# Weight conversion and K/Q staging reworked: half the gate/up tiles cast straight into SBUF in the first FFN block, and the half-swapped K copy made at load time

A Trainium2 kernel in raw Bass for eight cores, reviewed for correctness before it was run.

## The reference

~~~python
import numpy as np
import jax
import jax.numpy as jnp
def _softmax(x, axis=-1):
    return jax.nn.softmax(x, axis=axis)
def _gelu(x):
    return jax.nn.gelu(x, approximate=True)
def _silu(x):
    return jax.nn.silu(x)
def _sigmoid(x):
    return jax.nn.sigmoid(x)
def _layernorm(x, axis=-1, eps=1e-5):
    m = jnp.mean(x, axis=axis, keepdims=True)
    v = jnp.var(x, axis=axis, keepdims=True)
    return (x - m) / jnp.sqrt(v + eps)
def _scatter_add(tgt, idx, src, axis=0):
    return tgt.at[idx].add(src)
def _segment_sum(src, seg, n):
    return jax.ops.segment_sum(src, seg, n)
kernel_name = 'mk_sandwich_d1_jaxref_1024_491c61'
def setup_inputs(seed: int = 0):
    np.random.seed(seed)
    _w = jnp.asarray
    def _L0_attn_setup():
        import jax, jax.numpy as jnp
        import numpy as np
        HEADS = 8
        K_SIZE = 64
        key = jax.random.key(seed)
        k1, k2, k3, k4 = jax.random.split(key, 4)
        B, C, D = (4, 2048, 1024)
        return {'x': jax.random.normal(k1, (B, C, D), dtype=jnp.float32), 'Mq': jax.random.normal(k2, (D, HEADS * K_SIZE), dtype=jnp.float32) * 0.02, 'Mk': jax.random.normal(k3, (D, HEADS * K_SIZE), dtype=jnp.float32) * 0.02, 'Mv': jax.random.normal(k4, (D, 1024), dtype=jnp.float32) * 0.02}
    _L0_attn_in = _L0_attn_setup()
    def _L0_ffn_setup():
        import jax, jax.numpy as jnp
        import numpy as np
        DIM = 1024
        HIDDEN = 3072
        SCALE = 1.0 / 127.0
        def _dequant(w_int, dtype):
            return w_int.astype(dtype) * jnp.asarray(SCALE, dtype)
        key = jax.random.key(seed)
        k_x, k_g, k_u, k_d = jax.random.split(key, 4)
        x = jax.random.normal(k_x, (4, 2048, DIM), dtype=jnp.float32)
        w_gate = jax.random.randint(k_g, (HIDDEN, DIM), -127, 128, dtype=jnp.int32)
        w_up = jax.random.randint(k_u, (HIDDEN, DIM), -127, 128, dtype=jnp.int32)
        w_down = jax.random.randint(k_d, (DIM, HIDDEN), -127, 128, dtype=jnp.int32)
        return {'x': x, 'w_gate': w_gate, 'w_up': w_up, 'w_down': w_down}
    _L0_ffn_in = _L0_ffn_setup()
    _d = {
        "L0_attn_x": _L0_attn_in["x"],
        "L0_attn_Mq": _L0_attn_in["Mq"],
        "L0_attn_Mk": _L0_attn_in["Mk"],
        "L0_attn_Mv": _L0_attn_in["Mv"],
        "L0_ffn_w_gate": _L0_ffn_in["w_gate"],
        "L0_ffn_w_up": _L0_ffn_in["w_up"],
        "L0_ffn_w_down": _L0_ffn_in["w_down"],
    }
    _x0 = _d["L0_attn_x"]
    _d["L0_attn_x"] = jax.random.normal(jax.random.fold_in(jax.random.key(seed), 1), (16, 2048, 1024), dtype=_x0.dtype)
    del _x0
    return _d
def reference(L0_attn_x, L0_attn_Mq, L0_attn_Mk, L0_attn_Mv, L0_ffn_w_gate, L0_ffn_w_up, L0_ffn_w_down):
    def _L0_attn_ref(x, Mq, Mk, Mv):
        import jax, jax.numpy as jnp
        import numpy as np
        HEADS = 8
        K_SIZE = 64
        B, C, _ = x.shape
        H, K = (HEADS, K_SIZE)
        V = Mv.shape[1] // H
        q = (x @ Mq).reshape(B, H, C, K)
        k = (x @ Mk).reshape(B, H, C, K)
        v = (x @ Mv).reshape(B, H, C, V)
        scores = jnp.einsum('bhqk,bhck->bhqc', q, k).reshape(B * H, C, C)
        att = jax.nn.softmax(scores / jnp.sqrt(jnp.float32(K)), axis=1)
        att4 = att.reshape(B, C, H, C)
        out = jnp.einsum('bqhc,bhcd->bqhd', att4, v)
        return out.reshape(B, C, H * V)
    def _L0_ffn_ref(x, w_gate, w_up, w_down):
        import jax, jax.numpy as jnp
        import numpy as np
        DIM = 1024
        HIDDEN = 3072
        SCALE = 1.0 / 127.0
        def _dequant(w_int, dtype):
            return w_int.astype(dtype) * jnp.asarray(SCALE, dtype)
        wg = _dequant(w_gate, x.dtype)
        wu = _dequant(w_up, x.dtype)
        wd = _dequant(w_down, x.dtype)
        gate = jnp.einsum('bsd,hd->bsh', x, wg)
        up = jnp.einsum('bsd,hd->bsh', x, wu)
        h = jax.nn.silu(gate) * up
        return jnp.einsum('bsh,dh->bsd', h, wd)
    x = L0_attn_x
    x = x + _layernorm(_L0_attn_ref(_layernorm(x, axis=-1), L0_attn_Mq, L0_attn_Mk, L0_attn_Mv), axis=-1)
    x = x + _layernorm(_L0_ffn_ref(_layernorm(x, axis=-1), L0_ffn_w_gate, L0_ffn_w_up, L0_ffn_w_down), axis=-1)
    return x
~~~

## The kernel before

This version passed the check below.

~~~python
import numpy as np
from contextlib import ExitStack
import concourse.bass as bass
import concourse.mybir as mybir
from concourse.bass_utils import run_bass_kernel_spmd
from concourse.alu_op_type import AluOpType
F32 = mybir.dt.float32
BF16 = mybir.dt.bfloat16
I32 = mybir.dt.int32
AF = mybir.ActivationFunctionType
AL = AluOpType
NB = 2
D = 1024
HID = 3072
NHT = 24
EPS = 1e-5
EPS4 = 1e-5 * (254.0 * 127.0 * 127.0) ** 2
NBLK = 8
NKT = 256
LAG = 2
LEAD = 6.0
QUIET = 5
MM = 0.216
SPACE = 1.6
class Program:
    ENGINES = ("tensor", "scalar", "vector", "gpsimd", "sync")
    def __init__(self, nc, es):
        self.nc, self.es = nc, es
        self.h, self.count = {}, {}
        self.ops = {e: [] for e in self.ENGINES}
        self.now, self.pending, self.order = 0.0, [], 0
        self.beside = lambda share: None
        for e in ("tensor", "scalar", "vector", "gpsimd"):
            self.sem("c_" + e)
    def sem(self, name):
        self.h[name] = self.es.enter_context(self.nc.semaphore(name))
        self.count[name] = 0
        return name
    def put(self, eng, fn, waits, inc=None, amt=1):
        self.ops[eng].append(([w for w in waits if w is not None], fn, inc, amt))
        if inc is None:
            return None
        self.count[inc] += amt
        return (inc, self.count[inc])
    def act(self, fn, *waits):
        return self.put("scalar", fn, waits, "c_scalar")
    def dve(self, fn, *waits):
        return self.put("vector", fn, waits, "c_vector")
    def pool(self, fn, *waits):
        return self.put("gpsimd", fn, waits, "c_gpsimd")
    def mm(self, out, lhsT, rhs, start, stop, waits=(), done=False):
        return self.put(
            "tensor", lambda t: t.matmul(out, lhsT, rhs, start=start, stop=stop),
            waits, "c_tensor" if done else None)
    def dma(self, eng, dst, src, sem, *waits):
        return self.put(eng, lambda e: e.dma_start(dst, src), waits, sem, 16)
    def flip(self, dst, src, sem, *waits):
        return self.put("sync", lambda e: e.dma_start_transpose(dst, src), waits, sem, 16)
    def later(self, delay, fn):
        self.order += 1
        self.pending.append((self.now + delay, self.order, fn))
    def tick(self, cost):
        self.now += cost
        while True:
            due = sorted(p for p in self.pending if p[0] <= self.now)
            if not due:
                return
            self.pending.remove(due[0])
            due[0][2]()
    def spent(self, cost, share):
        self.tick(cost)
        self.beside(share)
    def drain(self):
        while self.pending:
            self.tick(1.0)
    def flush(self):
        with self.nc.Block("main") as block:
            for name in self.ENGINES:
                def body(eng, ops=self.ops[name]):
                    seen = {}
                    for waits, fn, inc, amt in ops:
                        for s, v in waits:
                            if seen.get(s, 0) < v:
                                seen[s] = v
                                eng.wait_ge(self.h[s], v)
                        if fn is None:
                            continue
                        made = fn(eng)
                        if inc is not None:
                            made.then_inc(self.h[inc], amt)
                getattr(block, name)(body)
def build():
    nc = bass.Bass("TRN2", target_bir_lowering=False, dynamic_dma_scratch_size=16384)
    x_hbm = nc.dram_tensor("x", [NB, 2048, D], F32, kind="ExternalInput").ap()
    mq_hbm = nc.dram_tensor("mq", [D, 512], F32, kind="ExternalInput").ap()
    mk_hbm = nc.dram_tensor("mk", [D, 512], F32, kind="ExternalInput").ap()
    mv_hbm = nc.dram_tensor("mv", [D, D], F32, kind="ExternalInput").ap()
    gu_hbm = nc.dram_tensor("gu", [NHT, 128, 2048], I32, kind="ExternalInput").ap()
    wd_hbm = nc.dram_tensor("wd", [NHT, 128, 1024], I32, kind="ExternalInput").ap()
    out_hbm = nc.dram_tensor("out", [NB, 2048, D], F32, kind="ExternalOutput").ap()
    gu_bf = nc.dram_tensor("gu_bf", [NHT, 128, 2048], BF16, kind="Internal").ap()
    qk_d = nc.dram_tensor("qk_d", [16, 128, 3072], BF16, kind="Internal").ap()
    v_d = nc.dram_tensor("v_d", [NB * 16, 128, 1024], BF16, kind="Internal").ap()
    es = ExitStack()
    P = Program(nc, es)
    def sb(name, shape, dt, scope=es):
        return scope.enter_context(nc.sbuf_tensor(name, shape, dt))
    def pt(name, shape, dt):
        return es.enter_context(nc.psum_tensor(name, shape, dt))
    q_xl = [P.sem(f"q_xl{i}") for i in range(4)]
    q_xnT = [P.sem(f"q_xnT{i}") for i in range(8)]
    q_w = [P.sem(f"q_w{i}") for i in range(3)]
    q_qks = [P.sem(f"q_qks{i}") for i in range(NBLK)]
    q_vs = [P.sem(f"q_vs{i}") for i in range(4)]
    q_qk = [P.sem(f"q_qk{i}") for i in range(2)]
    q_v = [P.sem(f"q_v{i}") for i in range(6)]
    q_x1 = [P.sem(f"q_x1{i}") for i in range(8)]
    q_x2T = [P.sem(f"q_x2T{i}") for i in range(8)]
    q_conv = [P.sem(f"q_conv{i}") for i in range(12)]
    q_wgu = [P.sem(f"q_wgu{i}") for i in range(4)]
    q_wd = P.sem("q_wd")
    q_out = [P.sem(f"q_out{i}") for i in range(8)]
    mhalf = sb("mhalf", [128, 2], F32)
    ident = sb("ident", [128, 128], BF16)
    io_p = sb("io_p", [128, 128], F32)
    io_c = sb("io_c", [128, 128], F32)
    bnA = sb("bnA", [128, 48], F32)
    mvA = sb("mvA", [128, 8], F32)
    vfA = sb("vfA", [128, 4], F32)
    rsA = sb("rsA", [128, 4], F32)
    nbA = sb("nbA", [128, 4], F32)
    bnB = sb("bnB", [128, 96], F32)
    mvB = sb("mvB", [128, 16], F32)
    vfB = sb("vfB", [128, 8], F32)
    rsB = sb("rsB", [128, 8], F32)
    nbB = sb("nbB", [128, 8], F32)
    bnC = sb("bnC", [128, 24], F32)
    mvC = sb("mvC", [128, 4], F32)
    vfC = sb("vfC", [128, 2], F32)
    rsC = sb("rsC", [128, 2], F32)
    nbC = sb("nbC", [128, 2], F32)
    accx = sb("accx", [128, 16], F32)
    ssum = sb("ssum", [128, 8], F32)
    rsx = sb("rsx", [128, 8], F32)
    E = [sb(f"E{i}", [128, 2048], BF16) for i in range(4)]
    vt = [sb(f"vt{i}", [128, 1024], BF16) for i in range(6)]
    qk = [sb(f"qk{i}", [128, 3072], BF16) for i in range(2)]
    x1 = [sb(f"x1_{i}", [128, 1024], F32) for i in range(8)]
    y2 = [sb(f"y2_{i}", [128, 1024], F32) for i in range(2)]
    x2 = [sb(f"x2_{i}", [128, 1024], BF16) for i in range(2)]
    x2T = [sb(f"x2T{i}", [128, 8 * 512], BF16) for i in range(2)]
    ramp = ExitStack()
    xl = [sb(f"xl{i}", [128, 1024], F32, ramp) for i in range(4)]
    xn = [sb(f"xn{i}", [128, 1024], BF16, ramp) for i in range(4)]
    wq = sb("wq", [128, 8 * 512], BF16, ramp)
    wk = sb("wk", [128, 8 * 512], BF16, ramp)
    wv = sb("wv", [128, 8 * 1024], BF16, ramp)
    xnT = [sb(f"xnT{i}", [128, 8 * 512], BF16, ramp) for i in range(2)]
    vst = [sb(f"vst{i}", [128, 2048], BF16, ramp) for i in range(4)]
    qst = [sb(f"qst{i}", [128, 2048], BF16, ramp) for i in range(2)]
    kst = [sb(f"kst{i}", [128, 2048], BF16, ramp) for i in range(2)]
    ramp.close()
    wgu = [sb(f"wgu{i}", [128, 2048], BF16) for i in range(4)]
    th = [sb(f"th{i}", [128, 512], F32) for i in range(2)]
    hT = sb("hT", [128, NHT * 512], BF16)
    wd = sb("wd_sb", [128, NHT * 1024], BF16)
    y4 = [sb(f"y4_{i}", [128, 1024], F32) for i in range(2)]
    Op = [pt(f"Op{i}", [128, 1024], F32) for i in range(2)]
    early = ExitStack()
    tp = [early.enter_context(nc.psum_tensor(f"tp{i}", [128, 1024], BF16)) for i in range(2)]
    early.close()
    Sp = pt("Sp", [128, 1024], F32)
    F = [pt(f"F{i}", [128, 512], F32) for i in range(2)]
    const_done = P.dve(lambda v: v.memset(mhalf[:, :], -0.5))
    P.pool(lambda g: g.iota(io_p[:, :], pattern=[[0, 128]], base=0, channel_multiplier=1,
                            allow_small_or_imprecise_dtypes=True))
    io_done = P.pool(lambda g: g.iota(io_c[:, :], pattern=[[1, 128]], base=0, channel_multiplier=0,
                                      allow_small_or_imprecise_dtypes=True))
    ident_done = P.dve(lambda v: v.tensor_tensor(ident[:, :], io_p[:, :], io_c[:, :], AL.is_equal), io_done)
    def ln_stats(src, bn, mv, vf, rs, s, eps, *waits):
        P.dve(lambda v: v.bn_stats(bn[:, 12 * s:12 * s + 6], src[:, 0:512]), *waits)
        t = P.dve(lambda v: v.bn_stats(bn[:, 12 * s + 6:12 * s + 12], src[:, 512:1024]))
        t = P.dve(lambda v: v.bn_aggr(mv[:, 2 * s:2 * s + 2], bn[:, 12 * s:12 * s + 12]), t)
        t = P.dve(lambda v: v.tensor_scalar(
            vf[:, s:s + 1], mv[:, 2 * s + 1:2 * s + 2], eps, None, AL.add), t)
        return P.pool(lambda g: g.tensor_tensor(
            rs[:, s:s + 1], vf[:, s:s + 1], mhalf[:, 0:1], AL.pow), t, const_done)
    def ln_apply(dst, src, mv, rs, s, *waits):
        return P.dve(lambda v: v.tensor_scalar(
            dst[:, :], src[:, :], mv[:, 2 * s:2 * s + 1], rs[:, s:s + 1],
            AL.subtract, AL.mult), *waits)
    def ln_shift(mv, rs, nb, s, ready):
        return P.pool(lambda g: g.tensor_scalar(
            nb[:, s:s + 1], mv[:, 2 * s:2 * s + 1], rs[:, s:s + 1], -1.0, AL.mult, AL.mult), ready)
    def ln_scale(dst, y, rs, nb, s, *waits):
        return P.act(lambda a: a.activation(dst[:, :], y[:, :], AF.Identity, bias=nb[:, s:s + 1],
                                            scale=rs[:, s:s + 1]), *waits)
    def add_tile(xt, y, *waits):
        return P.dve(lambda v: v.tensor_tensor(xt[:, :], xt[:, :], y[:, :], AL.add), *waits)
    xl_tok, xl_free, xn_tok, xn_read, xnT_tok, tp_free, proj_done = {}, {}, {}, {}, {}, {}, {}
    def load_x(T, *waits):
        xl_tok[T] = P.dma("sync", xl[T % 4][:, :],
                          x_hbm[T // 16, 128 * (T % 16):128 * (T % 16 + 1), :],
                          q_xl[T % 4], *waits)
    def ln1(T):
        s, blk, j = T % 4, T // 4, T % 4
        ready = ln_stats(xl[s], bnA, mvA, vfA, rsA, s, EPS, xl_tok[T])
        busy = xn_read[T - 4] if T >= 4 else None
        if blk < 5:
            ready = ln_shift(mvA, rsA, nbA, s, ready)
        def finish():
            if blk < 5:
                t = xn_tok[T] = ln_scale(xn[s], xl[s], rsA, nbA, s, ready, busy)
            else:
                t = ln_apply(xn[s], xl[s], mvA, rsA, s, ready, busy)
                xn_read[T] = xnT_tok[T] = P.flip(xnT_part(T), xn[s][:, :], q_xnT[4 * (blk % 2) + j],
                                                 t, proj_done[blk - 2])
            xl_free[T] = t
            if T + 4 < 32:
                load_x(T + 4, t, w_tok[0])
        P.later(2.2, finish)
    def xnT_part(T):
        return bass.AP(xnT[T // 4 % 2], 128 * (T % 4), [[4096, 128], [512, 8], [1, 128]])
    def turn(T):
        bank, dst = tp[T % 2], xnT_part(T)
        for dt in range(8):
            first = [xn_tok[T], tp_free.get(T - 2), ident_done] if dt == 0 else ()
            done = P.put("tensor", lambda e, dt=dt: e.transpose(
                bank[:, 128 * dt:128 * (dt + 1)], xn[T % 4][:, 128 * dt:128 * (dt + 1)],
                ident[:, :]), first, "c_tensor" if dt == 7 else None)
        xn_read[T] = done
        over = proj_done[T // 4 - 2] if T >= 8 else None
        if T in (2, 3):
            t = P.dve(lambda v: v.tensor_copy(dst, bank[:, :]), done, over)
        else:
            t = P.act(lambda a: a.copy(dst, bank[:, :]), done, over)
        xnT_tok[T] = tp_free[T] = t
    evac_n = [0]
    def evac(dst, bank, done, *waits):
        evac_n[0] += 1
        if evac_n[0] % 2:
            return P.dve(lambda v: v.tensor_copy(dst, bank), done, *waits)
        return P.act(lambda a: a.copy(dst, bank), done, *waits)
    bank_free = {}
    qk_stored, v_stored = {}, {}
    def proj_units(blk, banks):
        par = blk % 2
        xT = xnT[par]
        qk_ev, v_ev = {}, {}
        turn = [0]
        def bank():
            turn[0] += 1
            return banks[turn[0] % len(banks)]
        def group(lhs, rhs, ready):
            name, ap = bank()
            done = None
            for dt in range(8):
                first = [bank_free.get(name), *ready] if dt == 0 else ()
                done = P.mm(ap, lhs(dt), rhs(dt), dt == 0, dt == 7, first, done=dt == 7)
                if dt == 3:
                    P.spent(4 * MM, 0.5)
            return name, ap, done
        def qk_unit(which, i):
            w, st = (wq, qst[par]) if which == 0 else (wk, kst[par])
            ready = [w_tok[which], *(xnT_tok[4 * blk + j] for j in range(4))]
            name, ap, done = group(lambda dt: w[:, 512 * dt + 128 * i:512 * dt + 128 * (i + 1)],
                                   lambda dt: xT[:, 512 * dt:512 * (dt + 1)], ready)
            dst = bass.AP(st, 256 * i, [[2048, 128], [1024, 2], [1, 256]])
            prev = [qk_stored[blk - 2]] if blk >= 2 else []
            qk_ev[i] = bank_free[name] = evac(dst, ap, done, *prev)
            if i == 3:
                ev = [qk_ev[n] for n in range(4)]
                row = 2 * blk * 128 * 3072
                if which == 0:
                    P.dma("sync", bass.AP(qk_d.tensor, row, [[3072, 128], [128 * 3072, 2], [1, 1024]]),
                          bass.AP(st, 0, [[2048, 128], [1024, 2], [1, 1024]]), q_qks[blk], *ev)
                    return
                P.dma("sync", bass.AP(qk_d.tensor, row + 1024,
                                      [[3072, 128], [128 * 3072, 2], [1, 1024]]),
                      bass.AP(st, 0, [[2048, 128], [1024, 2], [1, 1024]]), q_qks[blk], *ev)
                for half in range(2):
                    qk_stored[blk] = P.dma(
                        "sync", bass.AP(qk_d.tensor, row + 2048 + 64 * half * 3072,
                                        [[3072, 64], [128 * 3072, 2], [1, 1024]]),
                        bass.AP(st, 64 * (1 - half) * 2048, [[2048, 64], [1024, 2], [1, 1024]]),
                        q_qks[blk], *ev)
        def v_unit(j, c2):
            ready = [w_tok[2], xnT_tok[4 * blk + j]]
            name, ap, done = group(lambda dt: xT[:, 512 * dt + 128 * j:512 * dt + 128 * (j + 1)],
                                   lambda dt: wv[:, 1024 * dt + 512 * c2:1024 * dt + 512 * (c2 + 1)],
                                   ready)
            if j == 3 and c2 == 1:
                proj_done[blk] = done
            half, hh = j % 2, j // 2
            st = vst[2 * par + half]
            dst = bass.AP(st, 1024 * c2 + 128 * hh, [[2048, 128], [256, 4], [1, 128]])
            v_ev[j, c2] = bank_free[name] = evac(dst, ap, done, v_stored.get((blk - 2, half)))
            if hh == 1 and c2 == 1:
                b, k4 = blk // 4, blk % 4
                v_stored[blk, half] = P.dma(
                    "sync", bass.AP(v_d.tensor, (16 * b + half) * 131072 + 256 * k4,
                                    [[1024, 128], [2 * 131072, 8], [1, 256]]),
                    bass.AP(st, 0, [[2048, 128], [256, 8], [1, 256]]), q_vs[2 * par + half],
                    *(v_ev[half + 2 * a, c] for a in range(2) for c in range(2)))
        units = [lambda w=w, i=i: qk_unit(w, i) for w in range(2) for i in range(4)]
        units += [lambda j=j, c=c: v_unit(j, c) for j in range(4) for c in range(2)]
        return units
    qk_tok, v_tok, exp_tok, vs_tok, av_tok = {}, {}, {}, {}, {}
    s_done, op_free, x1_tok, x1_out = {}, {}, {}, {}
    x2T_tok, s_at = {}, [0.0]
    def load_qk(G):
        qk_tok[G] = P.dma("sync", qk[G % 2][:, :], qk_d[G, :, :], q_qk[G % 2],
                          qk_stored[G // 2], s_done.get(16 * (G - 2) + 15))
    def load_v(K):
        b, t = K // 128, K % 16
        stored = [v_stored[4 * b + 2 + p, h] for p in range(2) for h in range(2)]
        v_tok[K] = P.dma("sync", vt[K % 6][:, :], v_d[16 * b + t, :, :], q_v[K % 6],
                         *stored, av_tok.get(K - 6))
    def load_x1(n):
        x1_tok[n] = P.dma("sync", x1[n % 8][:, :],
                          x_hbm[n // 16, 128 * (n % 16):128 * (n % 16 + 1), :], q_x1[n % 8],
                          x1_out[n - 8] if n >= 8 else None)
    def s_unit(K, c):
        G, t = K // 16, K % 16
        s_at[0] = P.now
        if c == 0 and t == 0 and G + 1 < 16:
            load_qk(G + 1)
        buf = qk[G % 2]
        m, half = t // 2, t % 2
        own, other = (1024, 2048) if m % 2 == 0 else (2048, 1024)
        col = 256 * (m // 2) + 128 * half
        free = exp_tok.get((K, 0)) if c else exp_tok.get((K - 1, 1))
        P.mm(Sp[:, 0:512], buf[0:64, own + col:own + col + 128],
             buf[0:64, 512 * c:512 * (c + 1)], True, True, [free, qk_tok[G]] + s_first)
        s_first.clear()
        done = P.mm(Sp[:, 512:1024], buf[64:128, other + col:other + col + 128],
                    buf[64:128, 512 * c:512 * (c + 1)], True, True, done=True)
        if c:
            s_done[K] = done
        e, a = E[K % 4], 2 * (K % 8) + c
        exp_tok[K, c] = P.act(
            lambda s: s.activation(e[:, 1024 * c:1024 * (c + 1)], Sp[:, :], AF.Exp, scale=0.125,
                                   accum_out=accx[:, a:a + 1]), done, av_tok.get(K - 4))
        if c:
            P.later(1.5, lambda: v_scale(K))
    def v_scale(K):
        s, v_ = K % 8, vt[K % 6]
        t = P.dve(lambda v: v.tensor_tensor(ssum[:, s:s + 1], accx[:, 2 * s:2 * s + 1],
                                            accx[:, 2 * s + 1:2 * s + 2], AL.add), exp_tok[K, 1])
        t = P.dve(lambda v: v.reciprocal(rsx[:, s:s + 1], ssum[:, s:s + 1]), t)
        vs_tok[K] = P.dve(lambda v: v.tensor_scalar(v_[:, :], v_[:, :], rsx[:, s:s + 1], None,
                                                    AL.mult), t, v_tok[K])
    def av_unit(K, part):
        G, t = K // 16, K % 16
        e, v_ = E[K % 4], vt[K % 6]
        for h in range(4 * part, 4 * part + 4):
            i, odd = h // 2, h % 2
            col = 1024 * (i // 2) + 512 * odd + 256 * (i % 2)
            for d in range(2):
                waits = []
                if h % 4 == 0 and d == 0:
                    waits = [vs_tok[K]] + (op_free.get((G - 1, part), []) if t == 0 else [])
                end = h % 4 == 3 and d == 1
                tok = P.mm(Op[d][:, 128 * h:128 * (h + 1)], e[:, col + 128 * d:col + 128 * (d + 1)],
                           v_[:, 128 * h:128 * (h + 1)], t == 0 and h % 4 == 0,
                           t == 15 and h % 4 == 3, waits, done=end)
        if t == 11 and part == 0:
            load_x1(2 * G)
            load_x1(2 * G + 1)
        if t == 15:
            unload(G, part, tok)
        if part == 1:
            av_tok[K] = tok
            if K + 6 < NKT:
                load_v(K + 6)
            if t == 15:
                ln2(G)
    def unload(G, c, done):
        lo, hi = 512 * c, 512 * (c + 1)
        busy = ln2_done.get(G - 1, [None, None])
        t0 = P.act(lambda a: a.copy(y2[0][:, lo:hi], Op[0][:, lo:hi]), done, busy[0])
        t1 = P.dve(lambda v: v.tensor_copy(y2[1][:, lo:hi], Op[1][:, lo:hi]), done, busy[1])
        op_free[G, c] = [t0, t1]
    def ln2(G):
        blk, a = G // 2, 2 * (G % 2)
        ready, shift, x1_done = {}, {}, {}
        def stats():
            for d in range(2):
                s = a + d
                ready[d] = ln_stats(y2[d], bnB, mvB, vfB, rsB, s, EPS, op_free[G, 0][d], op_free[G, 1][d])
                shift[d] = ln_shift(mvB, rsB, nbB, s, ready[d])
        def scale(d):
            t = ln_scale(y2[d], y2[d], rsB, nbB, a + d, shift[d])
            P.later(1.2, lambda: residual(d, t))
        def residual(d, t):
            n = 2 * G + d
            x1_done[d] = add_tile(x1[n % 8], y2[d], t, x1_tok[n])
            if d:
                ln2_done[G] = [x1_done[0], x1_done[1]]
                P.later(0.5, stats3)
        def stats3():
            for d in range(2):
                ready[d] = ln_stats(x1[(2 * G + d) % 8], bnB, mvB, vfB, rsB, 4 + a + d, EPS, x1_done[d])
            P.later(3.0, flip)
        def flip():
            for d in range(2):
                n, jj = 2 * G + d, 2 * (G % 2) + d
                t = ln_apply(x2[d], x1[n % 8], mvB, rsB, 4 + a + d, ready[d], x2T_tok.get(n - 2))
                dst = bass.AP(x2T[blk % 2], 128 * jj, [[4096, 128], [512, 8], [1, 128]])
                x2T_tok[n] = P.flip(dst, x2[d][:, :], q_x2T[4 * (blk % 2) + jj], t, up_done.get(blk - 2))
        P.later(1.5, stats)
        P.later(5.0, lambda: scale(0))
        P.later(7.0, lambda: scale(1))
    ln2_done, up_done = {}, {}
    wgu_tok, wgu_read, th_read, gu_free, ln4_done = {}, {}, {}, {}, {}
    def load_wgu(i):
        ht = i % NHT
        wgu_tok[i] = P.dma("sync", wgu[i % 4][:, :], gu_bf[ht, :, :], q_wgu[i % 4],
                           conv_tok[ht // 2], wgu_read.get(i - 4), *(xl_idle if i < 4 else ()))
    def gate_unit(n, ht):
        i = NHT * n + ht
        w, xT = wgu[i % 4], x2T[n % 2]
        for dt in range(8):
            first = [wgu_tok[i], bank_free.get("F0"),
                     *(x2T_tok[4 * n + j] for j in range(4))] if dt == 0 else ()
            done = P.mm(F[0][:, :], w[:, 128 * dt:128 * (dt + 1)], xT[:, 512 * dt:512 * (dt + 1)],
                        dt == 0, dt == 7, first, done=dt == 7)
            if dt == 3:
                P.spent(4 * MM, 0.5)
        t_ = th[i % 2]
        tanh = P.act(lambda s: s.activation(t_[:, :], F[0][:, :], AF.Tanh, scale=1.0 / 254.0),
                     done, th_read.get(i - 2), *(th_idle if i < 2 else ()))
        def finish():
            bank_free["F0"] = gated[i] = P.dve(lambda v: v.scalar_tensor_tensor(
                t_[:, :], t_[:, :], 1.0, F[0][:, :], AL.add, AL.mult), tanh)
        P.later(0.7, finish)
    gated = {}
    def up_unit(n, ht):
        i = NHT * n + ht
        w, xT, t_ = wgu[i % 4], x2T[n % 2], th[i % 2]
        for dt in range(8):
            first = [bank_free.get("F1")] if dt == 0 else ()
            done = P.mm(F[1][:, :], w[:, 1024 + 128 * dt:1024 + 128 * (dt + 1)],
                        xT[:, 512 * dt:512 * (dt + 1)], dt == 0, dt == 7, first, done=dt == 7)
            if dt == 3:
                P.spent(4 * MM, 0.5)
        wgu_read[i] = done
        if ht == NHT - 1:
            up_done[n] = done
        if i + 4 < NHT * NBLK:
            load_wgu(i + 4)
        dst = hT[:, 512 * ht:512 * (ht + 1)]
        bank_free["F1"] = th_read[i] = h_done[i] = P.dve(
            lambda v: v.tensor_tensor(dst, t_[:, :], F[1][:, :], AL.mult), done, gated[i],
            *(hT_idle if i < NHT else ()))
    h_done = {}
    def down_unit(n, j, part):
        half = part // 2
        for ht in range(12 * (part % 2), 12 * (part % 2) + 12):
            first = []
            if ht == 0:
                first = [bank_free[f"F{half}"], h_done[NHT * n + NHT - 2], *wd_tok]
            elif ht == NHT - 1:
                first = [h_done[NHT * n + NHT - 1]]
            tok = P.mm(F[half][:, :], hT[:, 512 * ht + 128 * j:512 * ht + 128 * (j + 1)],
                       wd[:, 1024 * ht + 512 * half:1024 * ht + 512 * (half + 1)],
                       ht == 0, ht == NHT - 1, first, done=ht == NHT - 1)
            if ht % 12 == 5:
                P.spent(6 * MM, 0.5)
        if part % 2:
            half_out(n, j, half, tok)
    def half_out(n, j, half, done):
        m = 4 * n + j
        y, s = y4[m % 2], m % 2
        busy, lo = ln4_done.get(m - 2), 512 * half
        if half == 0:
            t = P.act(lambda a: a.copy(y[:, 0:512], F[0][:, :]), done, busy)
        else:
            t = P.dve(lambda v: v.tensor_copy(y[:, 512:1024], F[1][:, :]), done, busy)
        bank_free[f"F{half}"] = t
        def stats():
            o = 12 * s + 6 * half
            b = P.dve(lambda v: v.bn_stats(bnC[:, o:o + 6], y[:, lo:lo + 512]), t)
            if half:
                b = P.dve(lambda v: v.bn_aggr(mvC[:, 2 * s:2 * s + 2], bnC[:, 12 * s:12 * s + 12]), b)
                b = P.dve(lambda v: v.tensor_scalar(
                    vfC[:, s:s + 1], mvC[:, 2 * s + 1:2 * s + 2], EPS4, None, AL.add), b)
                b = P.pool(lambda g: g.tensor_tensor(
                    rsC[:, s:s + 1], vfC[:, s:s + 1], mhalf[:, 0:1], AL.pow), b, const_done)
                b = ln_shift(mvC, rsC, nbC, s, b)
                P.later(2.5, lambda: scale(b))
        def scale(ready):
            t = ln_scale(y, y, rsC, nbC, s, ready)
            P.later(1.2, lambda: residual(t))
        def residual(t):
            ln4_done[m] = add_tile(x1[m % 8], y, t)
            P.later(1.0, store)
        def store():
            x1_out[m] = P.dma("sync", out_hbm[m // 16, 128 * (m % 16):128 * (m % 16 + 1), :],
                              x1[m % 8][:, :], q_out[m % 8], ln4_done[m])
        P.later(0.8, stats)
    side = [("s", K, c) for K in range(LAG) for c in range(2)]
    for K in range(NKT):
        for c in range(2):
            if K + LAG < NKT:
                side.append(("s", K + LAG, c))
            side.append(("av", K, c))
    side_at = [0]
    def run_side(upto):
        while side_at[0] < min(upto, len(side)):
            kind, K, c = side[side_at[0]]
            if kind == "s" and P.now - s_at[0] < SPACE and upto - side_at[0] < 6:
                return
            (s_unit if kind == "s" else av_unit)(K, c)
            side_at[0] += 1
            P.tick(0.42 if kind == "s" else 0.45)
    w_tok, conv_tok, wd_tok, s_first = {}, {}, [], []
    for T in range(4):
        load_x(T)
    def load_w(which, w, src, cols, *waits):
        w_tok[which] = P.dma("gpsimd", bass.AP(w, 0, [[8 * cols, 128], [cols, 8], [1, cols]]),
                             bass.AP(src.tensor, 0, [[cols, 128], [128 * cols, 8], [1, cols]]),
                             q_w[which], *waits)
    load_w(0, wq, mq_hbm, 512, xl_tok[0])
    for T in range(4):
        ln1(T)
        P.tick(1.75)
    load_w(1, wk, mk_hbm, 512)
    load_w(2, wv, mv_hbm, 1024)
    for T in range(4):
        P.tick(1.0)
        turn(T)
    def convert(c, *waits):
        conv_tok[c] = P.dma("gpsimd", gu_bf[2 * c:2 * c + 2, :, :], gu_hbm[2 * c:2 * c + 2, :, :],
                            q_conv[c], *waits)
    wide = [(f"O{i}", Op[i // 2][:, 512 * (i % 2):512 * (i % 2 + 1)]) for i in range(4)]
    narrow = [(f"F{i}", F[i][:, :]) for i in range(2)]
    u0, u1 = proj_units(0, wide), proj_units(1, wide)
    first = u0[0:8] + u1[0:8] + u0[8:16] + u1[8:16]
    rest = [u for blk in (2, 3) for u in proj_units(blk, wide)]
    norm_at = {0: 4, 1: 5, 2: 6, 3: 7, 13: 8, 14: 9, 15: 10, 16: 11,
               25: 12, 26: 13, 27: 14, 28: 15, 34: 16, 36: 17, 38: 18, 40: 19}
    turn_at = {24: 8, 25: 9, 26: 10, 27: 11, 33: 12, 34: 13, 35: 14, 36: 15, 49: 16, 51: 17, 53: 18, 55: 19}
    early_conv = {22: 0, 30: 1, 40: 2, 50: 3}
    later_conv = {(4, 12): 4, (5, 6): 5, (6, 0): 6, (6, 6): 7, (6, 12): 8, (7, 2): 9}
    for u, unit in enumerate(first + rest):
        if u == 8:
            for T in range(4, 8):
                turn(T)
        if u in turn_at:
            turn(turn_at[u])
        if u in norm_at:
            ln1(norm_at[u])
        unit()
        if u in early_conv:
            convert(early_conv[u], ("c_tensor", P.count["c_tensor"]))
        P.tick(4 * MM)
    for c in range(2):
        op_free[-1, c] = [bank_free[f"O{c}"], bank_free[f"O{2 + c}"]]
    s_first += [tp_free[18], tp_free[19]]
    load_qk(0)
    for K in range(6):
        load_v(K)
    main = [0.0]
    def beside_proj(share):
        main[0] += share
        if main[0] > QUIET:
            run_side(int(4 * (32 + LEAD) * (main[0] - QUIET) / (64 - QUIET)))
    P.beside = beside_proj
    for blk in range(4, 8):
        for u, unit in enumerate(proj_units(blk, narrow)):
            if u % 3 == 0 and u < 12 and blk < 7:
                ln1(4 * (blk + 1) + u // 3)
            unit()
            if (blk, u) in later_conv:
                convert(later_conv[blk, u], ("c_tensor", P.count["c_tensor"]))
            if blk == 7 and u == 4:
                xl_idle = [xl_free[T] for T in range(28, 32)]
                for i in range(4):
                    load_wgu(i)
            P.spent(4 * MM, 0.5)
    th_idle = [xn_read[T] for T in range(28, 32)]
    hT_idle = [proj_done[7]]
    ramp_idle = [proj_done[7], qk_stored[6], qk_stored[7], *(v_stored[b, h] for b in (6, 7) for h in range(2))]
    def load_wd(c, *waits):
        src = bass.AP(wd_hbm.tensor, 2 * c * 131072, [[1024, 128], [131072, 2], [1, 1024]])
        dst = bass.AP(wd, 2 * c * 1024, [[NHT * 1024, 128], [1024, 2], [1, 1024]])
        wd_tok[:] = [P.dma("gpsimd", dst, src, q_wd, *ramp_idle, *waits)]
    first_block = {2: lambda *w: convert(10, *w), 5: lambda *w: convert(11, *w)}
    for c in range(12):
        first_block[7 + 4 * c // 3] = lambda *w, c=c: load_wd(c, *w)
    UNITS = 2 * NHT + 16
    main = [0.0]
    def beside_ffn(share):
        main[0] += share
        run_side(int(4 * (32 * (1 + main[0] / UNITS) + LEAD)))
    P.beside = beside_ffn
    for n in range(NBLK):
        for ht in range(NHT):
            for unit in (gate_unit, up_unit):
                unit(n, ht)
                P.spent(4 * MM, 0.5)
            if n == 0 and ht in first_block:
                first_block[ht](("c_tensor", P.count["c_tensor"]))
        for j in range(4):
            for part in range(4):
                down_unit(n, j, part)
                P.spent(6 * MM, 0.5)
    P.drain()
    for i in range(8):
        P.put("sync", None, [(q_out[i], P.count[q_out[i]])])
    P.flush()
    es.close()
    return nc
_CACHE = {}
def kernel(L0_attn_x, L0_attn_Mq, L0_attn_Mk, L0_attn_Mv,
           L0_ffn_w_gate, L0_ffn_w_up, L0_ffn_w_down):
    x = np.ascontiguousarray(np.asarray(L0_attn_x, dtype=np.float32))
    mq = np.ascontiguousarray(np.asarray(L0_attn_Mq, dtype=np.float32))
    mk = np.ascontiguousarray(np.asarray(L0_attn_Mk, dtype=np.float32))
    mv = np.ascontiguousarray(np.asarray(L0_attn_Mv, dtype=np.float32))
    wg = np.asarray(L0_ffn_w_gate, dtype=np.int32).reshape(NHT, 128, 8, 128)
    wu = np.asarray(L0_ffn_w_up, dtype=np.int32).reshape(NHT, 128, 8, 128)
    gu = np.ascontiguousarray(np.stack([wg, wu], axis=1).transpose(0, 4, 1, 3, 2)).reshape(NHT, 128, 2048)
    wd = np.asarray(L0_ffn_w_down, dtype=np.int32).reshape(D, NHT, 128)
    wd = np.ascontiguousarray(wd.transpose(1, 2, 0))
    if "nc" not in _CACHE:
        _CACHE["nc"] = build()
    nc = _CACHE["nc"]
    in_maps = []
    for c in range(8):
        in_maps.append({
            "x": x[NB * c:NB * (c + 1)],
            "mq": mq, "mk": mk, "mv": mv, "gu": gu, "wd": wd,
        })
    res = run_bass_kernel_spmd(nc, in_maps, core_ids=list(range(8)))
    return np.concatenate([r["out"] for r in res.results], axis=0)
~~~

## The change

The change cuts DRAM traffic around the projection phase. `qk_d` now holds only Q and K, and the copy of K with its partition halves exchanged is produced by two small DMAs in `load_qk`. Only the first `CONV` = 12 gate/up tiles are pre-converted to bf16 in DRAM. The other twelve are cast from int32 directly into the `wgu` ring during the first FFN block, and `keep_wgu` writes each one back to `gu_bf` so that later blocks can load bf16.

~~~diff
--- before.py
+++ after.py
@@ -21,8 +21,9 @@
 LEAD = 6.0
 QUIET = 5
 MM = 0.216
 SPACE = 1.6
+CONV = 12
 class Program:
     ENGINES = ("tensor", "scalar", "vector", "gpsimd", "sync")
     def __init__(self, nc, es):
         self.nc, self.es = nc, es
@@ -98,9 +99,9 @@
     gu_hbm = nc.dram_tensor("gu", [NHT, 128, 2048], I32, kind="ExternalInput").ap()
     wd_hbm = nc.dram_tensor("wd", [NHT, 128, 1024], I32, kind="ExternalInput").ap()
     out_hbm = nc.dram_tensor("out", [NB, 2048, D], F32, kind="ExternalOutput").ap()
     gu_bf = nc.dram_tensor("gu_bf", [NHT, 128, 2048], BF16, kind="Internal").ap()
-    qk_d = nc.dram_tensor("qk_d", [16, 128, 3072], BF16, kind="Internal").ap()
+    qk_d = nc.dram_tensor("qk_d", [16, 128, 2048], BF16, kind="Internal").ap()
     v_d = nc.dram_tensor("v_d", [NB * 16, 128, 1024], BF16, kind="Internal").ap()
     es = ExitStack()
     P = Program(nc, es)
     def sb(name, shape, dt, scope=es):
@@ -115,10 +116,12 @@
     q_qk = [P.sem(f"q_qk{i}") for i in range(2)]
     q_v = [P.sem(f"q_v{i}") for i in range(6)]
     q_x1 = [P.sem(f"q_x1{i}") for i in range(8)]
     q_x2T = [P.sem(f"q_x2T{i}") for i in range(8)]
-    q_conv = [P.sem(f"q_conv{i}") for i in range(12)]
+    q_conv = [P.sem(f"q_conv{i}") for i in range(6)]
+    q_keep = [P.sem(f"q_keep{i}") for i in range(NHT)]
     q_wgu = [P.sem(f"q_wgu{i}") for i in range(4)]
+    q_wgc = [P.sem(f"q_wgc{i}") for i in range(4)]
     q_wd = P.sem("q_wd")
     q_out = [P.sem(f"q_out{i}") for i in range(8)]
     mhalf = sb("mhalf", [128, 2], F32)
     ident = sb("ident", [128, 128], BF16)
@@ -269,22 +272,12 @@
             prev = [qk_stored[blk - 2]] if blk >= 2 else []
             qk_ev[i] = bank_free[name] = evac(dst, ap, done, *prev)
             if i == 3:
                 ev = [qk_ev[n] for n in range(4)]
-                row = 2 * blk * 128 * 3072
-                if which == 0:
-                    P.dma("sync", bass.AP(qk_d.tensor, row, [[3072, 128], [128 * 3072, 2], [1, 1024]]),
-                          bass.AP(st, 0, [[2048, 128], [1024, 2], [1, 1024]]), q_qks[blk], *ev)
-                    return
-                P.dma("sync", bass.AP(qk_d.tensor, row + 1024,
-                                      [[3072, 128], [128 * 3072, 2], [1, 1024]]),
-                      bass.AP(st, 0, [[2048, 128], [1024, 2], [1, 1024]]), q_qks[blk], *ev)
-                for half in range(2):
-                    qk_stored[blk] = P.dma(
-                        "sync", bass.AP(qk_d.tensor, row + 2048 + 64 * half * 3072,
-                                        [[3072, 64], [128 * 3072, 2], [1, 1024]]),
-                        bass.AP(st, 64 * (1 - half) * 2048, [[2048, 64], [1024, 2], [1, 1024]]),
-                        q_qks[blk], *ev)
+                row = 2 * blk * 128 * 2048 + 1024 * which
+                qk_stored[blk] = P.dma(
+                    "sync", bass.AP(qk_d.tensor, row, [[2048, 128], [128 * 2048, 2], [1, 1024]]),
+                    bass.AP(st, 0, [[2048, 128], [1024, 2], [1, 1024]]), q_qks[blk], *ev)
         def v_unit(j, c2):
             ready = [w_tok[2], xnT_tok[4 * blk + j]]
             name, ap, done = group(lambda dt: xT[:, 512 * dt + 128 * j:512 * dt + 128 * (j + 1)],
                                    lambda dt: wv[:, 1024 * dt + 512 * c2:1024 * dt + 512 * (c2 + 1)],
@@ -308,10 +301,13 @@
     qk_tok, v_tok, exp_tok, vs_tok, av_tok = {}, {}, {}, {}, {}
     s_done, op_free, x1_tok, x1_out = {}, {}, {}, {}
     x2T_tok, s_at = {}, [0.0]
     def load_qk(G):
-        qk_tok[G] = P.dma("sync", qk[G % 2][:, :], qk_d[G, :, :], q_qk[G % 2],
-                          qk_stored[G // 2], s_done.get(16 * (G - 2) + 15))
+        buf, ready = qk[G % 2], [qk_stored[G // 2], s_done.get(16 * (G - 2) + 15)]
+        P.dma("sync", buf[:, 0:2048], qk_d[G, :, :], q_qk[G % 2], *ready)
+        for lo in (0, 64):
+            qk_tok[G] = P.dma("sync", buf[lo:lo + 64, 2048:3072], qk_d[G, 64 - lo:128 - lo, 1024:2048],
+                              q_qk[G % 2], *ready)
     def load_v(K):
         b, t = K // 128, K % 16
         stored = [v_stored[4 * b + 2 + p, h] for p in range(2) for h in range(2)]
         v_tok[K] = P.dma("sync", vt[K % 6][:, :], v_d[16 * b + t, :, :], q_v[K % 6],
@@ -414,10 +410,16 @@
     ln2_done, up_done = {}, {}
     wgu_tok, wgu_read, th_read, gu_free, ln4_done = {}, {}, {}, {}, {}
     def load_wgu(i):
         ht = i % NHT
+        if i < NHT and ht >= CONV:
+            wgu_tok[i] = P.dma("gpsimd", wgu[i % 4][:, :], gu_hbm[ht, :, :], q_wgc[i % 4], wgu_read[i - 4])
+            return
+        spill = [conv_tok[i - 4]] if CONV <= i - 4 < NHT else []
         wgu_tok[i] = P.dma("sync", wgu[i % 4][:, :], gu_bf[ht, :, :], q_wgu[i % 4],
-                           conv_tok[ht // 2], wgu_read.get(i - 4), *(xl_idle if i < 4 else ()))
+                           conv_tok[ht], wgu_read.get(i - 4), *spill, *(xl_idle if i < 4 else ()))
+    def keep_wgu(i):
+        conv_tok[i] = P.dma("sync", gu_bf[i, :, :], wgu[i % 4][:, :], q_keep[i], wgu_tok[i])
     def gate_unit(n, ht):
         i = NHT * n + ht
         w, xT = wgu[i % 4], x2T[n % 2]
         for dt in range(8):
@@ -429,8 +431,10 @@
                 P.spent(4 * MM, 0.5)
         t_ = th[i % 2]
         tanh = P.act(lambda s: s.activation(t_[:, :], F[0][:, :], AF.Tanh, scale=1.0 / 254.0),
                      done, th_read.get(i - 2), *(th_idle if i < 2 else ()))
+        if CONV <= i < NHT:
+            keep_wgu(i)
         def finish():
             bank_free["F0"] = gated[i] = P.dve(lambda v: v.scalar_tensor_tensor(
                 t_[:, :], t_[:, :], 1.0, F[0][:, :], AL.add, AL.mult), tanh)
         P.later(0.7, finish)
@@ -530,20 +534,20 @@
     for T in range(4):
         P.tick(1.0)
         turn(T)
     def convert(c, *waits):
-        conv_tok[c] = P.dma("gpsimd", gu_bf[2 * c:2 * c + 2, :, :], gu_hbm[2 * c:2 * c + 2, :, :],
-                            q_conv[c], *waits)
+        conv_tok[2 * c] = conv_tok[2 * c + 1] = P.dma(
+            "gpsimd", gu_bf[2 * c:2 * c + 2, :, :], gu_hbm[2 * c:2 * c + 2, :, :], q_conv[c], *waits)
     wide = [(f"O{i}", Op[i // 2][:, 512 * (i % 2):512 * (i % 2 + 1)]) for i in range(4)]
     narrow = [(f"F{i}", F[i][:, :]) for i in range(2)]
     u0, u1 = proj_units(0, wide), proj_units(1, wide)
     first = u0[0:8] + u1[0:8] + u0[8:16] + u1[8:16]
     rest = [u for blk in (2, 3) for u in proj_units(blk, wide)]
     norm_at = {0: 4, 1: 5, 2: 6, 3: 7, 13: 8, 14: 9, 15: 10, 16: 11,
                25: 12, 26: 13, 27: 14, 28: 15, 34: 16, 36: 17, 38: 18, 40: 19}
     turn_at = {24: 8, 25: 9, 26: 10, 27: 11, 33: 12, 34: 13, 35: 14, 36: 15, 49: 16, 51: 17, 53: 18, 55: 19}
-    early_conv = {22: 0, 30: 1, 40: 2, 50: 3}
-    later_conv = {(4, 12): 4, (5, 6): 5, (6, 0): 6, (6, 6): 7, (6, 12): 8, (7, 2): 9}
+    early_conv = {22: 0, 34: 1, 46: 2}
+    later_conv = {(4, 14): 3, (5, 12): 4, (6, 10): 5}
     for u, unit in enumerate(first + rest):
         if u == 8:
             for T in range(4, 8):
                 turn(T)
@@ -585,9 +589,9 @@
     def load_wd(c, *waits):
         src = bass.AP(wd_hbm.tensor, 2 * c * 131072, [[1024, 128], [131072, 2], [1, 1024]])
         dst = bass.AP(wd, 2 * c * 1024, [[NHT * 1024, 128], [1024, 2], [1, 1024]])
         wd_tok[:] = [P.dma("gpsimd", dst, src, q_wd, *ramp_idle, *waits)]
-    first_block = {2: lambda *w: convert(10, *w), 5: lambda *w: convert(11, *w)}
+    first_block = {}
     for c in range(12):
         first_block[7 + 4 * c // 3] = lambda *w, c=c: load_wd(c, *w)
     UNITS = 2 * NHT + 16
     main = [0.0]
~~~

## The check

The check is the build for the chip, then a run in the instruction-level simulator with its race detector on. The run must end, and the outputs must be finite and agree with the reference within bounds. The ways it can end:

A. it passes
B. a data race: two accesses to the same memory (SBUF, PSUM or DRAM) that nothing orders, a PSUM bank conflict among them
C. a semaphore race: a wait that different increments can meet, or an increment or clear that is not ordered with a wait and can change what the wait sees
D. deadlock or hang: instructions wait on each other for ever, whether the build finds the cycle, the simulator stops, or the run times out
E. NaN or inf turns up in an output or on the way
F. wrong values: finite, but they differ from the reference by more than the check allows
G. a read of memory that was never written or still holds another tile's data, or an access out of bounds
H. the build refuses the kernel: no space, an operand or instruction that the hardware rules do not allow, or a check of the builder such as low-precision accumulation
I. the chip stops the program with an error

## The review, before the run

**Q/K store.** `row = 2 * blk * 128 * 2048 + 1024 * which` with steps `[2048,128],[128*2048,2],[1,1024]` writes `qk_d[2blk+g, p, 1024*which+c]`. This fits the new shape. Two DMAs raise `q_qks[blk]` to 32. `qk_stored[blk]` briefly holds the value 16 after `which == 0`. The old code set it only after `which == 1` and still built, and the emission clock is unchanged, so every reader still picks up the final token, 32. Safe.

**Q/K load.** Rows 0–63 of columns 2048:3072 come from DRAM rows 64–127, and rows 64–127 come from rows 0–63. This is the same exchange as before. Three DMAs add 48 per trip, so `qk_tok[G]` is 48·(G//2+1). The loads for G+2 wait for `s_done` of G's last tile, and TensorE reached that only after seeing G's full 48. The three destinations are disjoint. Safe.

**Converted tiles 0–11.** `convert(0..5)` fills `conv_tok[0..11]`. All six calls are emitted before `load_wgu(0..3)` at block 7, unit 4. Safe.

**Reload from `gu_bf`.** In block 1, tiles 12–23 wait for `conv_tok[ht]`, which is now a `q_keep` token at 16. Each `q_keep` semaphore is used once. The DRAM read-after-write is ordered.

**Tokens and deadlock.** `q_wgu[s]` and `q_wgc[s]` are separate semaphores and each token carries its own name. There are about 102 semaphores, under the 256 on the core, of which some are reserved. Every wait names a value already emitted, so the in-order queues cannot form a cycle. The int32-to-bf16 cast is issued from gpsimd, as `load_wd` already does.

**The `wgu` ring (least trust).** A slot holding tile i in 12..23 now has two kinds of reader:
- TensorE, in `gate_unit` and `up_unit`, ending at `wgu_read[i]`.
- The sync-queue store `conv_tok[i] = P.dma("sync", gu_bf[i, :, :], wgu[i % 4][:, :], q_keep[i], wgu_tok[i])`.

The next writer of the slot must wait for both.

For i = 24..27 it does. The bf16 path adds `spill = [conv_tok[i - 4]] if CONV <= i - 4 < NHT else []`, which covers tiles 20..23.

For i = 16..23 it does not. These take the early branch: `P.dma("gpsimd", wgu[i % 4][:, :], gu_hbm[ht, :, :], q_wgc[i % 4], wgu_read[i - 4])` followed by `return`. The `spill` line lies after that return.

Take slot 0:
1. `load_wgu(12)` fills `wgu[0]` and raises `q_wgc0` to 16.
2. `gate_unit(0, 12)` emits `keep_wgu(12)`, a sync DMA reading `wgu[0]` and raising `q_keep12` on completion.
3. `up_unit(0, 12)` emits `load_wgu(16)`, a gpsimd DMA writing `wgu[0]`, waiting only for the c_tensor value of up tile 12.

The plain indirect order would be something gpsimd waits on that depends on `q_keep12`. Only sync ever waits on `q_keep` (tiles 24 and later). TensorE, VectorE and ScalarE never do, so along that route the c_tensor value carries nothing about the store. The store may also sit behind other waits in sync's queue. The Trainium skill's page "DMA: Bandwidth & Descriptors" says that nothing orders DMAs short of a completion semaphore.

This leaves eight unordered read/write pairs, stores 12..19 against loads 16..23. If a load overtakes its store, `gu_bf[12]` receives parts of tile 16 and blocks 1–7 use wrong weights. The store usually has several microseconds, so values may well survive in the simulator. A detector that works from ordering reports the pair regardless. Adding `conv_tok[i - 4]` to the early branch for i ≥ 16 would close it.

**Other areas.** PSUM use, numerics and the overlay of `wgu` on `xl` (`xl_idle` for i < 4) are untouched by the change.

Chances: A 8%, B 86%, C 1%, D 1%, E 0.5%, F 2%, G 0.5%, H 1%, I 0%.

Forecast: B

## The result

The version failed with a data race.

~~~text
RaceCondition: Single-core race (core 0)
WRITE(wgu0) without proper synchronization with prior op READ(wgu0) that updates q_keep12 to 16, but this WRITE only waited on q_keep12 >= 0. Both are SDMA packets (numbered per (queue, engine) ring, over the whole run, in the order their producers registered them): prior is packets on HWDGE queue of SP (qSPDynamicHW) engines 0,1,2,3,4,5,6,7,8,9,10,11,12,13,14,15 (#168 on engine 0); current is packets on SWDGE queue 0 (qPoolDynamic) engines 0,1,2,3,4,5,6,7,8,9,10,11,12,13,14,15 (#17 on engine 0): different DMA queues, and nothing but a waited semaphore orders packets across queues. Remedy: wai [cut]
Prior Instruction I-19488 :  SP DMACopy out=[dt.bfloat16@gu_bf_set+3145728:[[2048, 128], [1, 2048]]] in=[dt.bfloat16@wgu0_set:[[2048, 128], [1, 2048]]] queue=qSPDynamicHW mode=Copy oob_is_err=True cce_op=AluOpType.bypass single_packet=False ant_dge_precooked=True  update:S[q_keep12]+=16
Current Instruction I-18796 :  PL DMACopy out=[dt.bfloat16@wgu0_set:[[2048, 128], [1, 2048]]] in=[dt.int32@gu_set+4194304:[[2048, 128], [1, 2048]]] queue=qPoolDynamic mode=Copy oob_is_err=True cce_op=AluOpType.bypass single_packet=False ant_dge_precooked=False  update:S[q_wgc0]+=16
~~~

## The repair

A later version passed the same check. Against the failing version:

~~~diff
--- before.py
+++ after.py
@@ -411,12 +411,13 @@
     wgu_tok, wgu_read, th_read, gu_free, ln4_done = {}, {}, {}, {}, {}
     def load_wgu(i):
         ht = i % NHT
-        if i < NHT and ht >= CONV:
-            wgu_tok[i] = P.dma("gpsimd", wgu[i % 4][:, :], gu_hbm[ht, :, :], q_wgc[i % 4], wgu_read[i - 4])
-            return
         spill = [conv_tok[i - 4]] if CONV <= i - 4 < NHT else []
-        wgu_tok[i] = P.dma("sync", wgu[i % 4][:, :], gu_bf[ht, :, :], q_wgu[i % 4],
-                           conv_tok[ht], wgu_read.get(i - 4), *spill, *(xl_idle if i < 4 else ()))
+        if CONV <= i < NHT:
+            wgu_tok[i] = P.dma("gpsimd", wgu[i % 4][:, :], gu_hbm[ht, :, :], q_wgc[i % 4],
+                               wgu_read[i - 4], *spill)
+        else:
+            wgu_tok[i] = P.dma("sync", wgu[i % 4][:, :], gu_bf[ht, :, :], q_wgu[i % 4],
+                               conv_tok[ht], wgu_read.get(i - 4), *spill, *(xl_idle if i < 4 else ()))
     def keep_wgu(i):
         conv_tok[i] = P.dma("sync", gu_bf[i, :, :], wgu[i % 4][:, :], q_keep[i], wgu_tok[i])
     def gate_unit(n, ht):
~~~

## Why

**The fault.** In the first FFN block each `wgu` slot holding one of tiles 12 to 23 has two readers on unrelated queues. TensorE reads it in `gate_unit` and `up_unit`, and `wgu_read[i]` marks the end of that. The new store also reads it: `conv_tok[i] = P.dma("sync", gu_bf[i, :, :], wgu[i % 4][:, :], q_keep[i], wgu_tok[i])`. The next writer of the slot must wait for both.

The early branch of `load_wgu` waits for one only:

`wgu_tok[i] = P.dma("gpsimd", wgu[i % 4][:, :], gu_hbm[ht, :, :], q_wgc[i % 4], wgu_read[i - 4])`

It then returns. The line `spill = [conv_tok[i - 4]] if CONV <= i - 4 < NHT else []`, which names the store's token, stands after that return. It therefore serves only i = 24 to 27 and covers stores 20 to 23. Stores 12 to 19 are left unordered against loads 16 to 23.

**How the message comes about.** One gate/up tile is 128 × 2048 = 262144 elements.
- The prior read writes `gu_bf_set+3145728`. 3145728 / 262144 = 12, so it is `keep_wgu(12)`, emitted by `gate_unit(0, 12)`.
- The current write reads `gu_set+4194304`. 4194304 / 262144 = 16, so it is `load_wgu(16)`, emitted by `up_unit(0, 12)` through `load_wgu(i + 4)`.
- Both use slot 12 % 4 = 16 % 4 = 0, hence `wgu0`.

The write waits only for the matmul count after up tile 12. Nothing that this count depends on waits for `q_keep12`, so the tool reports that the write "only waited on q_keep12 >= 0". One transfer is on SP's hardware queue and the other on the gpsimd software queue, so no queue order stands in for the wait.

**The repair.** Two edits remove the fault. The `spill` line moves above the branch, and `*spill` joins the waits of the gpsimd DMA.
- For i = 12 to 15 the list is empty, since tiles 8 to 11 have no store.
- For i = 16 to 23 it is `[conv_tok[12]]` to `[conv_tok[19]]`. Each of these is a `q_keep` token at 16, which means the store has completed.

The token exists when it is looked up, because `gate_unit` calls `keep_wgu(i)` before `up_unit` calls `load_wgu(i + 4)`. The new wait closes no cycle: the store's own wait is for `wgu_tok[i]`, the slot's previous load, which is earlier in gpsimd's order, and whatever stands ahead of the store in sync's queue waits for values emitted before the new load. The cure is real, since the overwrite now cannot begin before the store has read the slot. The repaired version passed the same check.

The rest of that diff is form. `CONV <= i < NHT` is the same condition as `i < NHT and ht >= CONV`, and the `else` replaces the early `return`. The sync load keeps the waits it had. The `qk_d` reshaping, the three-DMA `load_qk` and the new conversion schedule are untouched by the repair and passed with it.

**Not settled.** The run shows one pair. The other seven (stores 13 to 19 against loads 17 to 23) follow from the same line by reading. The message names the store as the prior operation, but no run shows which transfer would move its bytes first on a chip, or whether any value was wrong.

## On a chip

It could do harm. The Trainium skill's page "DMA: Bandwidth & Descriptors" says that only a waited completion semaphore orders DMAs, so a cast load that overtakes a delayed store would leave parts of tile 16 in `gu_bf[12]`, and by the code blocks 1 to 7 would then compute with wrong weights. How often the store would lose is not shown; by the kernel's own `MM = 0.216` at least sixteen matmuls, some 3.5 µs, lie between the filling of the slot and the overwrite, and any delay behind other waits in sync's queue eats into that time.

## The review in hindsight

The review was right in letter, cause and place. The deciding step was to list both readers of a slot holding tiles 12 to 23, then ask of each later writer whether it waits for both. That showed "The `spill` line lies after that return."

It also closed that indirect route before concluding: "Only sync ever waits on `q_keep` (tiles 24 and later)." Without this step the matmul count in `wgu_read[12]` might have been taken to cover the store as well. Its example pair, store 12 against load 16 in slot 0, is the pair the tool reported.

One remark goes beyond what is shown: "The store usually has several microseconds, so values may well survive in the simulator." The sixteen matmuls between load and overwrite suggest the first half, but nothing shown measures the store's start behind sync's other waits. The forecast did not rest on it.

## What to carry to other kernels

When a change adds a reader to a ring buffer, such as a DMA that stores the slot elsewhere, check on every path that refills the slot whether it waits for that reader's completion as well as the old one's. Check each branch of the refill function separately, because a wait placed after an early `return` protects only the paths that reach it. A compute engine's count says nothing about a DMA it never waited for, directly or through another wait. Look for a waited completion semaphore between two DMAs on different queues that touch the same bytes, at least one of them writing, and do not take a shared queue as a substitute for it when the later DMA reads what the earlier one wrote.
